# A change to a kernel

A Trainium2 kernel in raw Bass. Each change is traced through the code before it is run; then its result is given, and at the end why.

## The inputs

From the reference program:

~~~python
kernel_name = 'mk_gnn_preln_d4_gnn_r32_c6fd5d'
~~~

The reference program's inputs, by name, type and shape:

~~~text
x: float32 [3125, 64]
src: int32 [103125]
dst: int32 [103125]
edge_attr_64: float32 [103125, 64]
edge_attr_64_n2: float32 [103125, 64]
edge_type_8: int32 [103125]
edge_weight: float32 [103125]
L0_gnn_W_self: float32 [2, 64, 64]
L0_gnn_W_neigh: float32 [2, 64, 64]
L0_gnn_b_neigh: float32 [2, 64]
L1_gnn_a_mu0: float32 [64]
L1_gnn_a_ls0: float32 [64]
L1_gnn_a_mu1: float32 [64]
L1_gnn_a_ls1: float32 [64]
L1_gnn_W0: float32 [64, 64]
L1_gnn_b0: float32 [64]
L1_gnn_W1: float32 [64, 64]
L1_gnn_b1: float32 [64]
L2_gnn_W1l: float32 [64, 320]
L2_gnn_b1l: float32 [320]
L2_gnn_W1r: float32 [64, 320]
L2_gnn_b1r: float32 [320]
L2_gnn_att1: float32 [5, 64]
L2_gnn_bias1: float32 [64]
L2_gnn_W2l: float32 [64, 320]
L2_gnn_b2l: float32 [320]
L2_gnn_W2r: float32 [64, 320]
L2_gnn_b2r: float32 [320]
L2_gnn_att2: float32 [5, 64]
L2_gnn_bias2: float32 [64]
L2_gnn_Wfc: float32 [64, 64]
L2_gnn_bfc: float32 [64]
L3_gnn_W1: float32 [8, 64, 64]
L3_gnn_Q1: float32 [8, 64, 4]
L3_gnn_K1: float32 [8, 64, 4]
L3_gnn_b1: float32 [64]
L3_gnn_W2: float32 [8, 64, 64]
L3_gnn_Q2: float32 [8, 64, 4]
L3_gnn_K2: float32 [8, 64, 4]
L3_gnn_b2: float32 [64]
~~~

## The kernel

This version passes the check below. Parts that the changes do not touch are left out, as marked.

~~~python
import concourse.bass as bass
from concourse import mybir
from concourse.alu_op_type import AluOpType as ALU
from contextlib import ExitStack
F32 = mybir.dt.float32
BF16 = mybir.dt.bfloat16
I32 = mybir.dt.int32
ACT = mybir.ActivationFunctionType
AX = mybir.AxisListType.X
P = 128
N = 3125
E = 103125
D = 64
# ... lines 14 to 30 left out
BANK = 512
R = 8
HA = 5
HR = 4
DR = D // HR
EPS = 1e-5
TINY = 1e-16
SLOPE = 0.2
# ... lines 39 to 41 left out
def build(nc, io, out):
    ctx = ExitStack()
    with ctx:
        phase = [0]
        def sb(name, shape, dt=F32, stack=ctx, side=None):
            return stack.enter_context(nc.sbuf_tensor(f"{name}_{phase[0]}", shape, dt, side=side))
        def pb(name, shape, dt=F32, stack=ctx):
            return stack.enter_context(nc.psum_tensor(f"{name}_{phase[0]}", shape, dt))
        def sem(name):
            return ctx.enter_context(nc.semaphore(name))
        meta = io["edge_fields"]
        chunk_row_dram = nc.dram_tensor("chunk_rows", [3, NS], I32, kind="Internal").ap()
        low_rows = nc.dram_tensor("low_rows", [NG, HALF, C], F32, kind="Internal").ap()
        types_dram = nc.dram_tensor("types", [P, 3, NS], I32, kind="Internal").ap()
        node_table = nc.dram_tensor("node_table", [N, D], F32, kind="Internal").ap()
        xl_rows = nc.dram_tensor("xl_rows", [BN, NB, HA * D + HA], F32, kind="Internal").ap()
        xl_table = nc.dram_tensor("xl_table", [N, HA * D + HA], F32, kind="Internal").ap()
        rel_table = nc.dram_tensor("rel_table", [N * R, D + HR], F32, kind="Internal").ap()
        turned_dram = nc.dram_tensor("onehots_turned", [NG, BN, HALF * P], BF16, kind="Internal").ap()
        onehots_dram = nc.dram_tensor("onehots_kept", [NG, P, HALF * BN], F32, kind="Internal").ap()
        stash_a = nc.dram_tensor("stash_a", [NG, P, HALF * (HA * D + HA)], F32, kind="Internal").ap()
        stash_r = nc.dram_tensor("stash_r", [NG, P, HALF * (D + HR)], F32, kind="Internal").ap()
        X = sb("X", [BN, NB, D])
        H = sb("H", [BN, NB, D])
        ident = sb("ident", [P, P])
        ident_b = sb("ident_b", [P, P], BF16)
        pos = sb("pos", [P, P])
        part = sb("part", [P, 1])
        dloc = sb("dloc", [P, NS])
        rows = sb("rows", [1, 2, NS], I32)
# ... lines 72 to 80 stand in the diff
        early = ExitStack()
# ... lines 82 to 88 stand in the diff
        low_all = sb("low_all", [P, NS], F32, early)
        high_all = sb("high_all", [P, NS], F32, early)
        fifth_all = sb("fifth_all", [P, NS], F32, early)
        dve_step = sem("dve_step")
        steps = [0]
        def link(ins):
            steps[0] += 1
            ins.then_inc(dve_step, 1)
            nc.vector.wait_ge(dve_step, steps[0])
        s_const = sem("constants_made")
        s_dst = sem("dst_loaded")
        s_cnt = sem("counts_made")
        s_sum = sem("counts_summed")
        s_idx = sem("row_indices_made")
        s_rowsT = sem("chunk_rows_turned")
        s_rowsC = sem("chunk_rows_copied")
        s_rowsD = sem("chunk_rows_in_dram")
        s_rowsS = sem("chunk_rows_loaded")
        s_got = sem("meta_gathered")
        s_slotT = sem("slots_turned")
        s_slotA = sem("slots_arranged")
        s_over = sem("low_rows_made")
        s_slotC = sem("slots_copied")
        s_slotD = sem("slots_in_dram")
        s_x = sem("weights_loaded")
        s_rows = sem("x_loaded")
        s_lowD = sem("low_rows_in_dram")
# ... lines 116 to 130 left out
        def norm(act, dve, part_of, st_tiles, scale=None):
# ... lines 132 to 138 left out
            link(v.tensor_reduce(mean[:, :], X[:, :, :], AX, ALU.add))
# ... lines 140 to 142 left out
            link(v.tensor_reduce(var[:, :], sq[:, :, :], AX, ALU.add))
# ... lines 144 to 159 left out
        with st:
# ... lines 161 to 192 left out
                          sb("sq", [BN, NB, D], F32, st), sb("var", [BN, NB], F32, st))
            valid = sb("valid", [P, NT, C], F32, st)
            over = sb("over", [P, NT, C], F32, st)
            lo_i = sb("lo_i", [P, NT, C], I32, st)
            ORDER = (SRC, TYPE, WEIGHT, SRC_TYPE, DLOC, SRC_LO, SRC_HI, SRC_FIFTH)
            def slot_of(slot):
                field = {SRC: 0, TYPE: 2, WEIGHT: 3}
                return fields[:, field[slot], :, :] if slot in field else fin[:, slot, :, :]
            ps_cnt = pb("ps_cnt", [P, BANK], F32, st)
            ps_row = pb("ps_row", [P, BANK], F32, st)
            ps_turn = pb("ps_turn", [P, 2, 2 * BANK], F32, st)
            with nc.Block() as block:
                @block.sync
                def _(sp):
                    sp.dma_start(dst_l[:, :], io["dst"].rearrange("(p k) -> p k", p=EP)).then_inc(s_dst, 16)
                    sp.dma_start(X[:, :, :], io["x"].rearrange("(b p) f -> p b f", p=BN)).then_inc(s_rows, 16)
                    for n, name in enumerate(("L0_gnn_b_neigh", "L1_gnn_b0", "L1_gnn_b1", "L2_gnn_bias1", "L2_gnn_bias2", "L2_gnn_bfc", "L3_gnn_b1", "L3_gnn_b2")):
                        for k in range(2 if n == 0 else 1):
                            v = io[name][k] if n == 0 else io[name]
                            sp.dma_start(bc_n[:, n + (k if n == 0 else 1), :], v.partition_broadcast(BN)).then_inc(s_x, 16)
                    for n, name in enumerate(("L1_gnn_a_mu0", "L1_gnn_a_ls0", "L1_gnn_a_mu1", "L1_gnn_a_ls1")):
                        sp.dma_start(e_ls[:, n, :], io[name].partition_broadcast(P)).then_inc(s_x, 16)
                    for n, name in enumerate(("L2_gnn_b1l", "L2_gnn_b1r", "L2_gnn_b2l", "L2_gnn_b2r")):
                        sp.dma_start(w2[D:D + 1, n, :], io[name].rearrange("(o f) -> o f", o=1)).then_inc(s_x, 16)
                    for n, name in enumerate(("L2_gnn_W1l", "L2_gnn_W1r", "L2_gnn_W2l", "L2_gnn_W2r")):
                        sp.dma_start(w2[0:D, n, :], io[name]).then_inc(s_x, 16)
                    for n in range(2):
# ... lines 220 to 231 stand in the diff
                                     rows7[:, k, :]).then_inc(s_rowsD, 16)
                    sp.wait_ge(s_rowsD, 48)
                    sp.dma_start(rows[0:1, :, :], chunk_row_dram[0:2, :].rearrange("k n -> (k n)").rearrange("(a k n) -> a k n", a=1, k=2)).then_inc(s_rowsS, 16)
                    sp.wait_ge(s_rowsS, 16)
                    write_rows(sp)
                    sp.wait_ge(s_x, 16 * 38)
                    sp.wait_ge(s_over, 1)
                    sp.dma_start(low_rows.rearrange("g q c -> (g q) c").rearrange("(t p) c -> p t c", p=P),
                                 over[:, :, :]).then_inc(s_lowD, 16)
                    sp.wait_ge(s_slotC, NREC + 1)
                    sp.dma_start(types_dram[:, 0:2, :], kept).then_inc(s_slotD, 16)
                    sp.dma_start(types_dram[:, 2, :], fifth_all[:, :].bitcast(I32)).then_inc(s_slotD, 16)
                    sp.wait_ge(s_slotD, 32)
                    sp.wait_ge(s_lowD, 16)
                @block.gpsimd
                def _(pool):
                    nc.gpsimd.iota(pos[:, :], [[1, P]], base=0, channel_multiplier=0,
                                   allow_small_or_imprecise_dtypes=True).then_inc(s_const, 1)
                    nc.gpsimd.iota(part[:, :], [[1, 1]], base=0, channel_multiplier=1,
                                   allow_small_or_imprecise_dtypes=True).then_inc(s_const, 1)
# ... lines 252 to 257 stand in the diff
                                                bass.IndirectOffsetOnAxis(e0i[:, t:t + 1], 0)).then_inc(s_got, 16)
                @block.tensor
                def _(pe):
                    pe.wait_ge(s_const, 4)
                    pe.wait_ge(s_cnt, 1)
                    nc.tensor.matmul(ps_cnt[:, 0:NB + 1], ones[0:EP, :], cnt[:, :], start=True, stop=True).then_inc(s_sum, 1)
                    pe.wait_ge(s_idx, 2)
                    for k in range(3):
                        last = nc.tensor.transpose(ps_row[0:NT, k * P:(k + 1) * P], be[:, k, :], ident[:, :])
                    last.then_inc(s_rowsT, 1)
                    for a, slot in enumerate(ORDER):
                        pe.wait_ge(s_slotA, a + 1)
                        if a >= 2:
                            pe.wait_ge(s_slotC, a - 1)
                        for t in range(NT):
                            last = nc.tensor.transpose(ps_turn[:, a % 2, t * P:(t + 1) * P], slot_of(slot)[:, t, :], ident[:, :])
                        last.then_inc(s_slotT, 1)
                @block.scalar
                def _(act):
                    act.wait_ge(s_rowsT, 1)
                    nc.scalar.activation(rows7[:, :, :], ps_row[0:NT, 0:3 * P].rearrange("t (k c) -> t k c", k=3),
                                         ACT.Copy).then_inc(s_rowsC, 1)
                    norm(act, None, "scalar", norm_tiles)
                    for a, slot in enumerate(ORDER):
                        act.wait_ge(s_slotT, a + 1)
                        dest = (src_all[:, :], kept[:, 0, :], dloc[:, :], weight_all[:, :], low_all[:, :], high_all[:, :],
                                kept[:, 1, :].bitcast(F32), fifth_all[:, :])[slot]
                        nc.scalar.activation(dest, ps_turn[:, a % 2, 0:NS], ACT.Copy).then_inc(s_slotC, 1)
                    act.wait_ge(s_x, 16 * 38)
                    for k in (1, 3):
                        last = nc.scalar.activation(e_ls[:, k, :], e_ls[:, k, :], ACT.Exp)
                    last.then_inc(s_slotC, 1)
                @block.vector
                def _(dve):
                    v = nc.vector
                    dve.wait_ge(s_const, 4)
                    link(v.tensor_scalar(ident[:, :], pos[:, :], part[:, 0:1], None, ALU.is_equal))
                    link(v.tensor_copy(ident_b[:, :], ident[:, :]))
                    dve.wait_ge(s_dst, 16)
                    v.memset(cnt[:, 0:1], 0.0)
                    v.memset(cnt[:, NB:NB + 1], float(E // EP))
                    link(v.tensor_copy(dst_f[:, :], dst_l[:, :]))
                    for b in range(1, NB):
                        link(v.tensor_scalar(cmp_l[:, :], dst_f[:, :], float(BN * b), None, ALU.is_lt, ALU.add,
                                             accum_out=cnt[:, b:b + 1]))
                    v.tensor_copy(t_f[:, 0:1], part[:, 0:1]).then_inc(s_cnt, 1)
                    dve.wait_ge(s_sum, 1)
                    link(v.tensor_copy(first[:, :], ps_cnt[:, 0:NB + 1]))
                    link(v.tensor_tensor(nb[:, :], first[:, 1:NB + 1], first[:, 0:NB], ALU.subtract))
                    link(v.tensor_scalar(t_i[:, :], nb[:, :], float(C - 1), None, ALU.add))
                    link(v.tensor_scalar(t_j[:, :], t_i[:, :], 7, None, ALU.arith_shift_right))
                    link(v.tensor_scalar(nch[:, :], t_j[:, :], 1.0, None, ALU.max))
                    link(v.tensor_tensor_scan(cs[:, :], ones[:, 0:NB], nch[:, :], 0.0, ALU.mult, ALU.add))
                    link(v.tensor_tensor(cs[:, :], cs[:, :], nch[:, :], ALU.subtract))
                    link(v.scalar_tensor_tensor(pad[:, :], cs[:, :], float(C), first[:, 0:NB], ALU.mult, ALU.subtract))
                    v.memset(dpad[:, 0:1], 0.0)
                    link(v.tensor_tensor(dpad[:, 1:NB], pad[:, 1:NB], pad[:, 0:NB - 1], ALU.subtract))
                    link(v.tensor_tensor(cmp[:, :, :], cid[:, :].unsqueeze(2).to_broadcast([P, NT, NB]),
                                         cs[:, :].unsqueeze(1).to_broadcast([P, NT, NB]), ALU.is_ge))
                    link(v.tensor_reduce(be[:, 0, :], cmp[:, :, :], AX, ALU.add))
                    link(v.tensor_scalar(be[:, 0, :], be[:, 0, :], -1.0, None, ALU.add))
                    link(v.tensor_tensor(prod[:, :, :], cmp[:, :, :], dpad[:, :].unsqueeze(1).to_broadcast([P, NT, NB]), ALU.mult))
                    link(v.tensor_reduce(padc[:, :], prod[:, :, :], AX, ALU.add))
                    link(v.tensor_tensor(prod[:, :, :], cmp[:, :, :], nb[:, :].unsqueeze(1).to_broadcast([P, NT, NB]), ALU.mult))
                    link(v.tensor_reduce(endc[:, :], prod[:, :, :], AX, ALU.add))
# ... lines 323 to 342 left out
                    v.scalar_tensor_tensor(fin[:, SRC_TYPE, :, :], a_src, float(R), fields[:, 2, :, :], ALU.mult, ALU.add).then_inc(s_slotA, 1)
# ... lines 344 to 465 left out
                         onehots_dram[bass.ds(K * i + k, 1), :, :].rearrange("o p r -> (o p) r")).then_inc(onehots_in[k].sem, 16)
        def zero_sums(ps, zero, banks):
            for k in range(banks):
                nc.tensor.matmul(ps[:, k * BANK:(k + 1) * BANK], zero[:, 0:P], zero[:, :], start=True, stop=True)
        def sum_chunk(ps_sum, S, j, M, width, at):
            return nc.tensor.matmul(ps_sum[0:BN, bass.ds(at, width)], S[:, j, :], M,
                                    start=False, stop=True, skip_group_check=True)
        def sums(ps_sum, width):
            return ps_sum[0:BN, 0:NB * P].rearrange("p (b f) -> p b f", f=P)[:, :, 0:width]
        def once(name):
            return sem(f"{name}_{phase[0]}")
        dense_ready = Counted("dense_ready")
        after_done = Counted("dense_after_done")
        turned_b = Counted("blocks_turned")
        copied_b = Counted("blocks_copied")
        multiplied_b = Counted("blocks_multiplied")
        taken_b = Counted("blocks_taken")
        xr_taken = Counted("xr_taken")
        def dense(cat, k, pieces, take, before=None, after=None, sp_program=None, between=None, act_between=None, also=None, slices=None):
            phase[0] += 1
            es = ExitStack()
            with es:
                catT = sb("catT", [P, 2, P], F32, es)
                ps_t = pb("ps_t", [P, 2, BANK], F32, es)
                ps_o = pb("ps_o", [P, 2, 2, BANK], F32, es)
                with nc.Block() as block:
                    @block.vector
# ... lines 493 to 498 stand in the diff
                            slices(dve, 0)
                        dve.sem_inc(dense_ready.sem, 1)
                        for b in range(NB):
                            if slices is not None and b % NW == 0 and b + NW < NB:
                                slices(dve, b // NW + 1)
                                dve.sem_inc(dense_ready.sem, 1)
                            dve.wait_ge(multiplied_b.sem, multiplied_b.at(b + 1))
                            take(dve, b, ps_o[0:BN, b % 2, :, :]).then_inc(taken_b.sem, 1)
                            if between is not None:
                                between(dve, b)
                        if after is not None:
                            dve.wait_ge(taken_b.sem, taken_b.at(NB))
                            after(dve)
                            dve.sem_inc(after_done.sem, 1)
                    @block.tensor
                    def _(pe):
                        pe.wait_ge(dense_ready.sem, dense_ready.at(1))
                        def turn(b):
                            if slices is not None and b > 0 and b % NW == 0:
                                pe.wait_ge(dense_ready.sem, dense_ready.at(b // NW + 1))
                            if b >= 2:
                                pe.wait_ge(copied_b.sem, copied_b.at(b - 1))
                            nc.tensor.transpose(ps_t[0:k, b % 2, 0:BN], cat[:, b, :], ident[0:BN, 0:BN]).then_inc(turned_b.sem, 1)
                        turn(0)
                        for b in range(NB):
                            if b + 1 < NB:
                                turn(b + 1)
# ... lines 526 to 530 left out
                            for n, w in enumerate(pieces):
                                last = nc.tensor.matmul(ps_o[0:BN, b % 2, n, 0:w.shape[1]], catT[0:w.shape[0], b % 2, 0:BN], w,
# ... lines 533 to 535 left out
                    def _(act):
                        for b in range(NB):
# ... lines 538 to 540 left out
                            nc.scalar.activation(catT[0:k, b % 2, 0:BN], ps_t[0:k, b % 2, 0:BN], ACT.Copy).then_inc(copied_b.sem, 1)
# ... lines 542 to 576 left out
        def load_low_row(sp, LR, i, k, fetch=FETCH):
# ... lines 578 to 601 left out
        def pick_rows(dve, HI, BR, ps_G, G, i, k, fetch=FETCH, rows_of=None):
# ... lines 603 to 611 left out
            for g in range(fetch):
# ... lines 613 to 617 left out
                v.tensor_reduce(dest[:, g, :], BR[:, (fetch * k + g) % 2, :, :], AX, ALU.add).then_inc(row_picked.sem, 1)
# ... lines 619 to 935 left out
        with ls:
# ... lines 937 to 941 left out
            for l in range(2):
                attribute_sums(AGG, io["edge_attr_64" if l == 0 else "edge_attr_64_n2"], e_ls[:, 2 * l, :], e_ls[:, 2 * l + 1, :], norm_of[:, 1, :])
# ... lines 944 to 949 left out
                def after(dve):
                    v = nc.vector
                    link(v.tensor_reduce(red[:, :], H[:, :, :], AX, ALU.max))
                    link(v.tensor_tensor(H[:, :, :], H[:, :, :], bcd(red[:, :]), ALU.subtract))
                if l == 0:
                    dense(AGG[:, :, :], D, [w1[:, l, :]], take, None, None, write_rows, between)
                    rows_over()
                else:
                    dense(AGG[:, :, :], D, [w1[:, l, :]], take, None, after)
            with nc.Block() as block:
# ... lines 960 to 963 left out
                def _(dve):
                    v = nc.vector
                    dve.wait_ge(exps, 1)
                    link(v.tensor_reduce(red[:, :], H[:, :, :], AX, ALU.add))
# ... lines 968 to 974 left out
        def segments_phase():
            phase[0] += 1
            es = ExitStack()
            with es:
# ... lines 979 to 986 left out
                ps_w = pb("ps_w", [P, BANK], F32, es)
                ends_made, ends_turned, links_made, links_turned, masks_made, masks_stored, products = (once(x) for x in (
                    "ends_made", "ends_turned", "links_made", "links_turned", "masks_made", "masks_stored", "weight_products"))
                with nc.Block() as block:
                    @block.vector
                    def _(dve):
                        v = nc.vector
                        link(v.tensor_copy(ends[:, 0, :, :], key[:, :, 0].unsqueeze(2).to_broadcast([P, NT, HA])))
                        v.tensor_copy(ends[:, 1, :, :], key[:, :, C - 1].unsqueeze(2).to_broadcast([P, NT, HA])).then_inc(ends_made, 1)
                        v.memset(masks[:, CONT, :, 0:1], 0.0)
                        link(v.tensor_tensor(masks[:, CONT, :, 1:C], key[:, :, 1:C], key[:, :, 0:C - 1], ALU.is_equal))
                        link(v.tensor_scalar(masks[:, PEN_L, :, :], masks[:, CONT, :, :], -1.0, -FAR, ALU.add, ALU.mult))
                        v.memset(masks[:, PEN_R, :, C - 1:C], FAR)
                        link(v.tensor_copy(masks[:, PEN_R, :, 0:C - 1], masks[:, PEN_L, :, 1:C]))
                        link(v.tensor_scalar(masks[:, LAST, :, 0:C - 1], masks[:, CONT, :, 1:C], -1.0, 1.0, ALU.mult, ALU.add))
                        dve.wait_ge(ends_turned, 1)
                        link(v.tensor_copy(ends_r[:, :, :], ps_r[0:HA, :, 0:NS]))
                        link(v.tensor_tensor(single[:, :], ends_r[:, 0, :], ends_r[:, 1, :], ALU.is_equal))
                        v.memset(row_m[:, LINK_C, 0:1], 0.0)
                        v.memset(link_n[:, NS - 1:NS], 0.0)
                        link(v.tensor_tensor(row_m[:, LINK_C, 1:NS], ends_r[:, 0, 1:NS], ends_r[:, 1, 0:NS - 1], ALU.is_equal))
                        link(v.tensor_copy(link_n[:, 0:NS - 1], row_m[:, LINK_C, 1:NS]))
                        link(v.tensor_tensor(row_m[:, ROW_C, :], row_m[:, LINK_C, :], single[:, :], ALU.mult))
                        link(v.tensor_scalar(row_m[:, ROW_L, :], row_m[:, ROW_C, :], -1.0, -FAR, ALU.add, ALU.mult))
                        link(v.tensor_scalar(row_m[:, LINK_L, :], row_m[:, LINK_C, :], -1.0, -FAR, ALU.add, ALU.mult))
                        link(v.tensor_scalar(row_m[:, LINK_R, :], link_n[:, :], -1.0, -FAR, ALU.add, ALU.mult))
                        link(v.tensor_tensor(single[:, :], single[:, :], link_n[:, :], ALU.mult))
                        link(v.tensor_scalar(row_m[:, ROW_R, :], single[:, :], -1.0, -FAR, ALU.add, ALU.mult))
                        dve.sem_inc(links_made, 1)
                        dve.wait_ge(links_turned, 1)
                        link(v.tensor_scalar(masks[:, LAST, :, C - 1], ps_c[:, 0:NT * HA].rearrange("p (t h) -> p t h", h=HA)[:, :, 0],
# ... lines 1018 to 1024 stand in the diff
                        for k in range(2):
                            for t in range(NT):
                                last = nc.tensor.transpose(ps_r[0:HA, k, t * P:(t + 1) * P], ends[:, k, t, :], ident[:, :])
                        last.then_inc(ends_turned, 1)
                        for l in range(2):
                            for k in range(2):
                                for r in range(R):
                                    n = ((l * 2 + k) * R + r) * HR
                                    last = nc.tensor.matmul(ps_w[0:D, n:n + HR], w3t[:, l, r, :], kq[:, l, r, k, :], start=True, stop=True)
                        last.then_inc(products, 1)
                        pe.wait_ge(links_made, 1)
                        for t in range(NT):
                            last = nc.tensor.transpose(ps_c[:, t * HA:(t + 1) * HA], link_n[:, t * P:(t + 1) * P], ident[0:HA, 0:HA])
                        last.then_inc(links_turned, 1)
                    @block.sync
                    def _(sp):
                        sp.wait_ge(masks_made, 1)
                        sp.dma_start(masks_dram, masks[:, :, :, :].rearrange("p m t c -> p (m t c)")).then_inc(masks_stored, 16)
                        sp.dma_start(row_masks_dram, row_m[:, :, :].rearrange("p m c -> p (m c)")).then_inc(masks_stored, 16)
            return masks_stored
        sm_masks_in = Counted("masks_loaded")
        sm_turned_in = Counted("scores_turned")
        sm_copied_in = Counted("scores_copied")
        sm_exp_asked = Counted("exps_asked_for")
        sm_exp_made = Counted("exps_made")
        sm_ends_made = Counted("ends_made")
# ... lines 1051 to 1061 left out
        def softmax_phase(SCORE, heads, leaky, with_self, masks):
            phase[0] += 1
            es = ExitStack()
            with es:
# ... lines 1066 to 1081 left out
                with nc.Block() as block:
# ... lines 1083 to 1131 left out
                    def _(dve):
# ... lines 1133 to 1173 left out
                        for h in range(heads):
                            dve.wait_ge(sm_copied_in.sem, sm_copied_in.at(h + 1))
                            if leaky:
                                link(v.scalar_tensor_tensor(A[:, h, :], A[:, h, :], SLOPE, A[:, h, :], ALU.mult, ALU.max))
# ... lines 1178 to 1243 left out
        def pair_scores(SCORE, XR, l, masks):
            phase[0] += 1
            FA = HA * D
            GW = FA + HA
            PW = FA + 2 * HA
# ... lines 1249 to 1253 left out
            with es:
                IDX = sb("index", [P, K, HALF], I32, es)
                G = sb("gathered_rows", [P, U, GW], F32, es)
# ... lines 1257 to 1259 left out
                Z = sb("z", [P, ZB, QD, GW], F32, es)
# ... lines 1261 to 1263 left out
                with nc.Block() as block:
                    @block.sync
                    def _(sp):
                        def turn(i, last_turn):
                            for k in range(K):
                                stash_group(sp, G, GW, stash_a, i, k)
# ... lines 1270 to 1284 left out
                    def _(pool):
# ... lines 1286 to 1289 left out
                        gather_loop(pool, G, GW, xl_table, IDX, added_and_stashed)
# ... lines 1291 to 1308 left out
                    def _(act):
# ... lines 1310 to 1317 left out
                        def turn(i, last_turn):
                            for m in range(PT):
                                act.wait_ge(dest_made.sem, dest_made.at(PT * i + m + 1))
                                nc.scalar.activation(SCORE[:, bass.ds(i * U + 2 * m, 2), HA:2 * HA], ps_Z[:, m % 2, :, GW:PW],
# ... lines 1322 to 1333 left out
                    def _(dve):
                        v = nc.vector
                        def add(i, p):
# ... lines 1337 to 1341 left out
                            for e in range(2):
                                j = QD * p + 2 * e
                                dve.wait_ge(self_kept.sem, self_kept.at(2 * n + e + 1))
                                v.tensor_tensor(Z[:, p % ZB, 2 * e:2 * e + 2, :], G[:, j:j + 2, :], ps_Z[:, e, :, 0:GW], ALU.add).then_inc(z_made.sem, 1)
                        def weigh(i, p):
                            i, p = i + p // QT, p % QT
                            z = Z[:, p % ZB, :, 0:FA]
                            dve.wait_ge(z_made.sem, z_made.at(2 * (QT * i + p + 1)))
                            v.scalar_tensor_tensor(z, z, 0.0, ps_att[:, 0:FA].unsqueeze(1).to_broadcast([P, QD, FA]), ALU.max, ALU.mult).then_inc(mult_made.sem, 1)
                        def reduce(i, p):
                            dve.wait_ge(mult_made.sem, mult_made.at(QT * i + p + 1))
                            v.tensor_reduce(RED[:, p % 2, :, :], Z[:, p % ZB, :, 0:FA].rearrange("p c (h f) -> p c h f", f=D), AX, ALU.add).then_inc(reduced.sem, 1)
                        def score(i, p):
                            dve.wait_ge(reduced.sem, reduced.at(QT * i + p + 1))
                            v.tensor_tensor(SCORE[:, bass.ds(i * U + QD * p, QD), 0:HA], RED[:, p % 2, :, :], Z[:, p % ZB, :, FA:GW], ALU.add).then_inc(scored.sem, 1)
# ... lines 1357 to 1364 left out
                        link(v.tensor_scalar(ps_att[:, 0:FA], att_bc[:, l, :], 1.0 - SLOPE, None, ALU.mult))
# ... lines 1366 to 1381 left out
        def relation_scores(SCORE, XQ, src_type, types, fifths, l, masks):
            phase[0] += 1
            FR = D + HR
            ONE = 1
            LAST_J = HALF - ONE
            es = ExitStack()
            with es:
                IDX = sb("index", [P, K, HALF], I32, es)
                G = sb("gathered_rows", [P, U, FR], F32, es)
                ST = sb("onehots_turned", [P, U, P], BF16, es)
                T1 = sb("onehots_type", [P, K, HALF, 3 * R], F32, es)
                PQ = sb("picked", [P, K, HALF, 3 * R, HR], F32, es)
                thrice = sb("types_thrice", [P, 3 * R], F32, es)
                RED = sb("query_scores", [P, K, HALF, HR], F32, es)
                LR = sb("low_rows", [P, K, P], F32, es)
                OT = sb("low_onehots", [P, K, ONE, FIVE, P], BF16, es)
                HI = sb("fifth_onehots", [P, K, ONE, FIVE], F32, es)
                HP = sb("table_parts", [BN, 3, FIVE, D, FIVE], BF16, es)
                rest = sb("table_rest", [BN, FIVE, D, FIVE], F32, es)
                BR = sb("rows_by_feature", [P, 2, D, FIVE], F32, es)
                XF = sb("fetched_rows", [P, 2, D], F32, es)
                XT = sb("fetched_turned", [D, 2, P], F32, es)
                WB = sb("rows_by_type", [P, FR, R], F32, es)
                QH = HALF // 2
                QW = 3 * R * HR
                ps_Q = pb("ps_Q", [P, 2, BANK], F32, es)
                ps_G = pb("ps_G", [P, 2, BANK], F32, es)
# ... lines 1409 to 1416 stand in the diff
                        def turn(i, last_turn):
                            for k in range(K):
                                chunks_free(sp, i, k)
                                load_turned(sp, ST, i, k)
                                if not last_turn:
                                    load_low_row(sp, LR, i + 1, k, ONE)
                        for k in range(K):
                            load_low_row(sp, LR, 0, k, ONE)
                        load_masks(sp, masks)
                        with sp.Fori(0, TURNS - 1) as i:
                            turn(i, False)
                        turn(TURNS - 1, True)
                        for c in stashed:
                            sp.wait_ge(c.sem, c.at(16 * TURNS))
                    @block.gpsimd
                    def _(pool):
                        gather_loop(pool, G, FR, rel_table, IDX, rows_free, LAST_J)
                    @block.tensor
                    def _(pe):
                        def turn_rows(i, k):
                            i, k = i + k // K, k % K
                            n = K * i + k
                            pe.wait_ge(row_picked.sem, row_picked.at(n + 1))
                            pe.sem_inc(pe_seen, 1)
                            pe.wait_ge(rows_kept.sem, rows_kept.at(n))
                            pe.sem_inc(pe_seen, 1)
                            nc.tensor.transpose(ps_X[0:D, 0:P], XF[:, k % 2, :], ident[:, :]).then_inc(rows_turned.sem, 1)
                        def rows_by_type(i, k):
# ... lines 1445 to 1448 left out
                            nc.tensor.matmul(ps_W[:, 0:D * R], XT[:, k % 2, :], by_type, start=True, stop=True)
                            nc.tensor.matmul(ps_W[:, D * R:FR * R], XT[:, k % 2, :], keys_by_type, start=True, stop=True).then_inc(typed_made.sem, 1)
# ... lines 1451 to 1508 left out
                    def _(dve):
                        v = nc.vector
                        def types_at(i, k):
                            i, k = i + k // K, k % K
                            v.tensor_tensor(T1[:, k, :, :], thrice[:, :].unsqueeze(1).to_broadcast([P, HALF, 3 * R]),
                                            types[:, bass.ds(i * U + HALF * k, HALF)].unsqueeze(2).to_broadcast([P, HALF, 3 * R]), ALU.is_equal).then_inc(leaky_made.sem, 1)
                        def pick_type(i, k):
# ... lines 1516 to 1520 left out
                            v.tensor_tensor(WB[:, :, :], ps_W[:, 0:FR * R].rearrange("p (f r) -> p f r", r=R),
                                            T1[:, k, LAST_J, 0:R].unsqueeze(1).to_broadcast([P, FR, R]), ALU.mult).then_inc(typed_picked.sem, 1)
# ... lines 1523 to 1525 left out
                            v.tensor_reduce(G[:, HALF * k + LAST_J, :], WB[:, :, :], AX, ALU.add).then_inc(row_typed.sem, 1)
# ... lines 1527 to 1530 left out
                        def turn(i, last_turn):
                            for k in range(K):
# ... lines 1533 to 1535 left out
                                v.tensor_tensor(PQ[:, k, :, :, :].rearrange("p (b c) x h -> p b (c x) h", b=2),
                                                ps_Q[:, :, 0:QH * QW].rearrange("p b (x h) -> p b x h", h=HR),
                                                T1[:, k, :, :].rearrange("p (b c) x -> p b (c x)", b=2).unsqueeze(3).to_broadcast([P, 2, QH * 3 * R, HR]),
                                                ALU.mult).then_inc(mult_made.sem, 1)
                                dve.wait_ge(mult_made.sem, mult_made.at(n + 1))
                                v.tensor_reduce(RED[:, k, :, :], PQ[:, k, :, :, :].rearrange("p c x h -> p c h x"), AX, ALU.add).then_inc(reduced.sem, 1)
# ... lines 1542 to 1556 left out
                        link(v.tensor_copy(thrice[:, :].rearrange("p (s r) -> p s r", r=R), pos[:, 0:R].unsqueeze(1).to_broadcast([P, 3, R])))
# ... lines 1558 to 1697 left out
                        c.over(GROUPS)
                    act_multiplied.over(AO * GROUPS)
                    for c in onehots_in:
                        c.over(16 * LT)
                else:
                    onehot_made.over(GROUPS)
        until_stored = ExitStack()
        masks_stored = segments_phase()
        early.close()
        norm_phase()
        hold, own_rows = None, None
        for l in range(2):
            FA = HA * D
            GW = FA + HA
            PW = FA + 2 * HA
            ls = ExitStack()
            with ls:
                phase[0] += 1
                SCORE = sb("score", [P, NS, 2 * HA], F32, ls)
                xs = ExitStack()
                with xs:
                    XR = sb("xr", [BN, NB * PW], F32, xs)
                    XRv = XR[:, :].rearrange("p (b f) -> p b f", f=PW)
                    BG = 5
                    xt = ExitStack()
                    with xt:
                        XLg = sb("xl", [BN, 2, BG, GW], F32, xt)
# ... lines 1725 to 1740 stand in the diff
                                dve.wait_ge(xl_stored, 32 * (g - 1))
                            return nc.vector.tensor_copy(XLg[:, g % 2, b % BG, :], ps[:, 0, 0:GW])
                        def take_xr(act, b, ps_o):
                            for of in (b - 1, b) if b == NB - 1 else (b - 1,) if b > 0 else ():
                                act.wait_ge(multiplied_b.sem, multiplied_b.at(of + 1))
                                nc.scalar.activation(XRv[:, of, 0:GW], ps_o[0:BN, of % 2, 1, 0:GW], ACT.Copy).then_inc(xr_taken.sem, 1)
                        def between(dve, b):
                            if b % BG != BG - 1:
                                return
                            v = nc.vector
                            g = b // BG
                            xl, xr = XLg[:, g % 2, :, :], XRv[:, g * BG:(g + 1) * BG, :]
                            dve.wait_ge(xr_taken.sem, xr_taken.at(b + 1))
                            dve.wait_ge(taken_b.sem, taken_b.at(b + 1))
                            link(v.tensor_tensor(TMP[:, :, :], xl, xr[:, :, 0:GW], ALU.add))
                            link(v.scalar_tensor_tensor(TMP[:, :, 0:FA], TMP[:, :, 0:FA], 0.0, att_l[:, :].unsqueeze(1).to_broadcast([BN, BG, FA]), ALU.max, ALU.mult))
                            link(v.tensor_reduce(own_red[:, :, :], TMP[:, :, 0:FA].rearrange("p b (h f) -> p b h f", f=D), AX, ALU.add))
                            link(v.tensor_tensor(xr[:, :, GW:PW], own_red[:, :, :], TMP[:, :, FA:GW], ALU.add))
                        def store(sp, l=l):
                            if l == 0:
                                sp.wait_ge(masks_stored, 32)
                            for g in range(NB // BG):
                                if g >= 1:
                                    sp.wait_ge(xl_stored, 32 * g)
                                sp.wait_ge(taken_b.sem, taken_b.at((g + 1) * BG))
                                sp.dma_start(xl_table.rearrange("(b p) f -> p b f", p=BN)[:, g * BG:(g + 1) * BG, :], XLg[:, g % 2, :, :]).then_inc(xl_stored, 16)
                                sp.dma_start(xl_rows[:, g * BG:(g + 1) * BG, :], XLg[:, g % 2, :, :]).then_inc(xl_stored, 16)
                            sp.wait_ge(xl_stored, 32 * (NB // BG))
                        dense(H[:, :, :], D, [WA[:, 0, :], WA[:, 1, :]], take, before, None, store, between, take_xr, xr_taken,
# ... lines 1770 to 1782 left out
                XL = sb("xl_again", [BN, NB, GW], F32, hold, "right")
# ... lines 1784 to 1787 left out
                shared_sums(SUM, SCORE, HA, GW, stash_a, True, load_xl)
                phase[0] += 1
                def own_rows(dve, g, SUM=SUM, XL=XL, lone=lone, xl_back=xl_back, l=l):
# ... lines 1791 to 1796 left out
                    heads = XL[:, some, 0:FA].rearrange("p b (h f) -> p b h f", f=D)
# ... lines 1798 to 1811 left out
        with AGG_s:
# ... lines 1813 to 1817 left out
            dense(H[:, :, :], D, [wfc[:, :]], take, None, after, load_types, slices=own_rows)
        hold.close()
        norm_phase()
        for l in range(2):
            FR = D + HR
            ls = ExitStack()
            with ls:
                phase[0] += 1
                SCORE = sb("score", [P, NS, HR], F32, ls)
                xs = ExitStack()
                with xs:
                    XQ = sb("query_parts", [BN, NB * 3 * R * HR], BF16, xs)
                    XQv = XQ[:, :].rearrange("p (b s f) -> p b s f", s=3, f=R * HR)
                    xt = ExitStack()
                    with xt:
                        T3 = sb("rel_rows", [BN, NB, R, FR], F32, xt)
                        Q3 = sb("queries", [BN, NB * R * HR], F32, xt)
                        Q3v = Q3[:, :].rearrange("p (b f) -> p b f", b=NB)
                        rel_stored = once("rel_stored")
                        def take(dve, b, ps, T3=T3, Q3v=Q3v):
                            v = nc.vector
                            v.tensor_copy(T3[:, b, :, 0:D], ps[:, 0, :].rearrange("p (r f) -> p r f", f=D))
                            v.tensor_copy(T3[:, b, :, D:FR], ps[:, 1, 0:R * HR].rearrange("p (r h) -> p r h", h=HR))
                            return v.tensor_copy(Q3v[:, b, :], ps[:, 1, R * HR:2 * R * HR])
# ... lines 1842 to 1851 left out
                        def store(sp, T3=T3, rel_stored=rel_stored):
                            for g in range(NB // NW):
                                sp.wait_ge(taken_b.sem, taken_b.at(NW * (g + 1)))
                                sp.dma_start(rel_table.rearrange("(b p r) w -> p b (r w)", p=BN, r=R)[:, NW * g:NW * (g + 1), :],
                                             T3[:, NW * g:NW * (g + 1), :, :].rearrange("p b r w -> p b (r w)")).then_inc(rel_stored, 16)
                            sp.wait_ge(rel_stored, 16 * (NB // NW))
                        dense(H[:, :, :], D, [w3[:, l, :, :].rearrange("p r f -> p (r f)"), wkq[:, l, :, :, :].rearrange("p k r h -> p (k r h)")],
# ... lines 1859 to 1862 left out
                softmax_phase(SCORE, HR, True, False, masks)
                kept.close()
                SUM = sb("sums", [BN, NB, D + HR], F32, ls)
                shared_sums(SUM, SCORE, HR, FR, stash_r, False)
                with nc.Block() as block:
                    @block.vector
                    def _(dve):
# ... lines 1870 to 1872 left out
                        link(v.tensor_tensor(H[:, :, :].rearrange("p b (h f) -> p b h f", h=HR), SUM[:, :, 0:D].rearrange("p b (h f) -> p b h f", h=HR),
                                             SUM[:, :, D:].unsqueeze(3).to_broadcast([BN, NB, HR, DR]), ALU.mult))
# ... lines 1875 to 1885 left out
_INS = ['x', 'src', 'dst', 'edge_attr_64', 'edge_attr_64_n2', 'edge_type_8', 'edge_weight', 'L0_gnn_W_self', 'L0_gnn_W_neigh', 'L0_gnn_b_neigh', 'L1_gnn_a_mu0', 'L1_gnn_a_ls0', 'L1_gnn_a_mu1', 'L1_gnn_a_ls1', 'L1_gnn_W0', 'L1_gnn_b0', 'L1_gnn_W1', 'L1_gnn_b1', 'L2_gnn_W1l', 'L2_gnn_b1l', 'L2_gnn_W1r', 'L2_gnn_b1r', 'L2_gnn_att1', 'L2_gnn_bias1', 'L2_gnn_W2l', 'L2_gnn_b2l', 'L2_gnn_W2r', 'L2_gnn_b2r', 'L2_gnn_att2', 'L2_gnn_bias2', 'L2_gnn_Wfc', 'L2_gnn_bfc', 'L3_gnn_W1', 'L3_gnn_Q1', 'L3_gnn_K1', 'L3_gnn_b1', 'L3_gnn_W2', 'L3_gnn_Q2', 'L3_gnn_K2', 'L3_gnn_b2']
_TURNED = ('L0_gnn_W_self', 'L0_gnn_W_neigh', 'L3_gnn_W1', 'L3_gnn_W2')
def kernel(**inputs):
# ... lines 1889 to 1893 left out
    arrays, io = {}, {}
    def give(name, a):
        a = _np.ascontiguousarray(a)
        arrays[f"in_{name}_dram"] = a
        io[name] = nc.dram_tensor(f"in_{name}_dram", a.shape, _mybir.dt.from_np(a.dtype), kind="ExternalInput").ap()
# ... lines 1899 to 1912 left out
    build(nc, io, out)
    r = _run(nc, [arrays], core_ids=[0])
    return r.results[0]["out_0_dram"]
~~~

## The check

Each version is built for the chip and then run in the instruction-level simulator with its race detector on. The run must end, and the outputs must be finite and agree with the reference within bounds. A version can fail by a data race, a semaphore race, a deadlock, NaN or inf, wrong values, a read of memory that it has not written, or a refusal by the build. The simulator fills memory that was never written with NaN and refuses most reads of bytes that still belong to an earlier tile.

## Change 1, to the kernel above

~~~diff
--- before.py
+++ after.py
@@ -72,9 +72,9 @@
         bc_n = sb("bc_n", [BN, 9, D])
         att_bc = sb("att_bc", [P, 2, HA * D])
         w2 = sb("w2", [D + 1, 4, HA * D])
-        wfc = sb("wfc", [D, D])
-        w3 = sb("w3", [D, 2, R, D])
-        wkq = sb("wkq", [D, 2, 2, R, HR])
+        wfc = sb("wfc", [P, D])
+        w3 = sb("w3", [P, 2, R, D])
+        wkq = sb("wkq", [P, 2, 2, R, HR])
         deg_in = sb("deg_in", [BN, NB])
         deg_out = sb("deg_out", [BN, NB])
         src_all = sb("src_all", [P, NS], I32)
@@ -82,7 +82,7 @@
         key = sb("key", [P, NT, C], F32, early)
         e_ls = sb("e_ls", [P, 4, D], F32, early)
         w0 = sb("w0", [P, 2, D], F32, early)
-        w1 = sb("w1", [D, 2, D], F32, early)
+        w1 = sb("w1", [P, 2, D], F32, early)
         w3t = sb("w3t", [D, 2, R, D], F32, early)
         kq = sb("kq", [D, 2, R, 2, HR], F32, early)
         weight_all = sb("weight_all", [P, NS], F32, early)
@@ -220,12 +220,12 @@
                         sp.dma_start(att_bc[:, n, :], io[f"L2_gnn_att{n + 1}"].rearrange("h f -> (h f)").partition_broadcast(P)).then_inc(s_x, 16)
                         sp.dma_start(w0[0:D, n, :], io["L0_gnn_W_self_T"][n]).then_inc(s_x, 16)
                         sp.dma_start(w0[D:P, n, :], io["L0_gnn_W_neigh_T"][n]).then_inc(s_x, 16)
-                        sp.dma_start(w1[:, n, :], io[f"L1_gnn_W{n}"]).then_inc(s_x, 16)
-                        sp.dma_start(w3[:, n, :, :], io[f"L3_gnn_W{n + 1}"].rearrange("r i o -> i r o")).then_inc(s_x, 16)
+                        sp.dma_start(w1[0:D, n, :], io[f"L1_gnn_W{n}"]).then_inc(s_x, 16)
+                        sp.dma_start(w3[0:D, n, :, :], io[f"L3_gnn_W{n + 1}"].rearrange("r i o -> i r o")).then_inc(s_x, 16)
                         sp.dma_start(w3t[:, n, :, :], io[f"L3_gnn_W{n + 1}_T"].rearrange("r i o -> i r o")).then_inc(s_x, 16)
                         sp.dma_start(kq[:, n, :, 0, :], io[f"L3_gnn_K{n + 1}"].rearrange("r i o -> i r o")).then_inc(s_x, 16)
                         sp.dma_start(kq[:, n, :, 1, :], io[f"L3_gnn_Q{n + 1}"].rearrange("r i o -> i r o")).then_inc(s_x, 16)
-                    sp.dma_start(wfc[:, :], io["L2_gnn_Wfc"]).then_inc(s_x, 16)
+                    sp.dma_start(wfc[0:D, :], io["L2_gnn_Wfc"]).then_inc(s_x, 16)
                     sp.wait_ge(s_rowsC, 1)
                     for k in range(3):
                         sp.dma_start(chunk_row_dram[k, :].rearrange("(t c) -> t c", t=NT),
@@ -252,6 +252,8 @@
                     nc.gpsimd.iota(cid[:, :], [[P, NT]], base=0, channel_multiplier=1,
                                    allow_small_or_imprecise_dtypes=True).then_inc(s_const, 1)
                     nc.gpsimd.memset(ones[:, :], 1.0).then_inc(s_const, 1)
+                    for w in (w1[D:P, :, :], w3[D:P, :, :, :], wkq[D:P, :, :, :, :], wfc[D:P, :]):
+                        nc.gpsimd.memset(w, 0.0)
                     pool.wait_ge(s_idx, 1)
                     for t in range(NT):
                         pool.indirect_dma_start(got[:, t, :, :].rearrange("p c a -> p (c a)"), None, meta,
@@ -493,6 +495,8 @@
                     def _(dve):
                         if before is not None:
                             before(dve)
+                        if k < P:
+                            link(nc.vector.memset(catT[:, :, :], 0.0))
                         if also is not None:
                             link(nc.vector.memset(catT[k:k + 1, :, :], 1.0))
                         if slices is not None:
@@ -1018,7 +1022,7 @@
                                              -1.0, 1.0, ALU.mult, ALU.add))
                         dve.sem_inc(masks_made, 1)
                         dve.wait_ge(products, 1)
-                        link(v.tensor_copy(wkq[:, :, :, :, :].rearrange("p l k r h -> p (l k r h)"), ps_w[0:D, 0:4 * R * HR]))
+                        link(v.tensor_copy(wkq[0:D, :, :, :, :].rearrange("p l k r h -> p (l k r h)"), ps_w[0:D, 0:4 * R * HR]))
                     @block.tensor
                     def _(pe):
                         pe.wait_ge(ends_made, 1)
@@ -1409,8 +1413,8 @@
                 ps_W = pb("ps_W", [P, 2 * BANK], F32, es)
                 ps_X = pb("ps_X", [P, BANK], F32, es)
                 ids = pb("ps_ids", [P, BANK], F32, es)
-                by_type = w3[:, l, :, :].rearrange("i r f -> i f r")
-                keys_by_type = wkq[:, l, 0, :, :].rearrange("i r h -> i h r")
+                by_type = w3[0:D, l, :, :].rearrange("i r f -> i f r")
+                keys_by_type = wkq[0:D, l, 0, :, :].rearrange("i r h -> i h r")
                 with nc.Block() as block:
                     @block.sync
                     def _(sp):
@@ -1725,16 +1729,17 @@
                         TMP = sb("own_z", [BN, BG, GW], F32, xt)
                         own_red = sb("own_red", [BN, BG, HA], F32, xt)
                         att_l = sb("att_above", [BN, FA], F32, xt)
-                        WA = sb("weights_att", [D + 1, 2, GW], F32, xt)
+                        WA = sb("weights_att", [P, 2, GW], F32, xt)
                         xl_stored = once("xl_stored")
                         def before(dve):
                             v = nc.vector
                             link(v.tensor_scalar(att_l[:, :], att_bc[0:BN, l, :], 1.0 - SLOPE, None, ALU.mult))
+                            link(v.memset(WA[:, :, :], 0.0))
                             for k in range(2):
-                                link(v.tensor_copy(WA[:, k, 0:FA], w2[:, 2 * l + k, :]))
-                                link(v.tensor_tensor(TMP[0:D + 1, 0, 0:FA], WA[:, k, 0:FA], att_bc[0:D + 1, l, :], ALU.mult))
-                                link(v.tensor_reduce(WA[:, k, FA:GW], TMP[0:D + 1, 0, 0:FA].rearrange("p (h f) -> p h f", f=D), AX, ALU.add))
-                                link(v.tensor_scalar(WA[:, k, FA:GW], WA[:, k, FA:GW], SLOPE, None, ALU.mult))
+                                link(v.tensor_copy(WA[0:D + 1, k, 0:FA], w2[:, 2 * l + k, :]))
+                                link(v.tensor_tensor(TMP[0:D + 1, 0, 0:FA], WA[0:D + 1, k, 0:FA], att_bc[0:D + 1, l, :], ALU.mult))
+                                link(v.tensor_reduce(WA[0:D + 1, k, FA:GW], TMP[0:D + 1, 0, 0:FA].rearrange("p (h f) -> p h f", f=D), AX, ALU.add))
+                                link(v.tensor_scalar(WA[0:D + 1, k, FA:GW], WA[0:D + 1, k, FA:GW], SLOPE, None, ALU.mult))
                         def take(dve, b, ps):
                             g = b // BG
                             if b % BG == 0 and g >= 2:
~~~

### Trace

1. The hunks, in order.
- `wfc`, `w3`, `wkq`: partition count goes from D = 64 to P = 128; free sizes unchanged.
- `w1`: `[D, 2, D]` becomes `[P, 2, D]`.
- The sync loads of `w1`, `w3`, `wfc` now write rows `0:D`; still one `s_x` increment of 16 each.
- GpSimd gains four memsets to 0.0 of rows `D:P` of `w1`, `w3`, `wkq`, `wfc`, with no increment.
- `dense`, vector: when `k < P`, a linked memset of the whole `catT` (`[P, 2, P]` fp32), before the ones row.
- `segments_phase`: the copy from `ps_w` writes `wkq[0:D]`.
- `relation_scores`: `by_type` and `keys_by_type` slice rows `0:D`.
- Layer 2: `WA` becomes `[P, 2, GW]`; `before` memsets it whole, then fills rows `0:D + 1`.

2. Space. A tensor reserves its bytes on all 128 partitions whatever its partition count. Bytes per partition stay the same: `w3` 2·8·64·4 = 4096, `wkq` 2·2·8·4·4 = 512, `wfc` 256, `w1` 512, `WA` 2·325·4 = 2600. No tensor is added, so SBUF and PSUM totals stand.

3. DMA shapes and counts. `w1[0:D, n, :]` is 64×64, `w3[0:D, n, :, :]` is 64×8×64, `wfc[0:D, :]` is 64×64: the same shapes as before. The count behind `16 * 38`: biases 2 + 7 = 9, `e_ls` 4, `w2` bias rows 4, `w2` weights 4, the `n` loop 8 × 2 = 16, `wfc` 1, total 38. It agrees with `sp.wait_ge(s_x, 16 * 38)`.

4. Do the GpSimd memsets overlap the loads? The memsets write partitions 64..127; the DMAs write 0..63 of `w1`, `w3` and `wfc`. The bytes are disjoint, so these need no order between them. The operands are SBUF, fp32, start partition 64, 64 partitions: legal for GpSimd. Among themselves they name four different tensors. Their neighbours on the queue are `memset(ones)` before and the indirect DMAs after, which touch `got`, `meta` and `e0i`, none of the four.

5. Who reads rows 64..127, and what orders that read after the memsets? The matmul in `dense` takes `catT[0:w.shape[0], b % 2, 0:BN]` and `w`. The callers pass `w1[:, l, :]`, `wfc[:, :]`, `w3[:, l, :, :]`, `wkq[:, l, :, :, :]` unsliced, so `w.shape[0]` is now 128 and TensorE reads the zeroed rows. The memsets carry no `then_inc`; `s_const` reaches 4 with `memset(ones)`, which precedes them, so that wait does not cover them. `s_got` is incremented by DMAs issued later on the same queue, and issue order is not completion, so it is not counted as cover. What remains is the end of the first `with nc.Block() as block:`; every reader sits in a later block, each `dense` opening its own. The Trainium skill does not say what a block's end guarantees.

6. The printed lines do show what this kernel gets from a block boundary. The last vector instruction of `segments_phase`, the copy into `wkq`, is followed only by `link`, a wait on the vector engine's own `dve_step`. TensorE reads `wkq` blocks later with `pe.wait_ge(dense_ready.sem, ...)` and nothing naming that copy. In the first block, the DMA writes to `w1` are waited for only by sync and scalar (`s_x`), and no printed TensorE line waits on `s_x`. `early.close()` also frees memory for reuse with no semaphore. So boundaries order engines against each other. The open question is whether a boundary also covers an instruction with no increment and no wait after it. The printed `v.memset(dpad[:, 0:1], 0.0)` kind is covered by a later linked instruction, which is a different case. The GpSimd memsets are followed on their queue by DMAs only. This stays a possible race, not a certain one.

7. The `catT` memset. `link` increments `dve_step` on completion and makes vector wait, so the memset has finished before `memset(catT[k:k + 1, :, :], 1.0)` (row 64, same bytes, also linked) and before `dve.sem_inc(dense_ready.sem, 1)`. Does ScalarE's write `catT[0:k, b % 2, 0:BN]` race with it? For b = 0, TensorE runs `pe.wait_ge(dense_ready.sem, dense_ready.at(1))`, then the transpose, which increments `turned_b`. The scalar waits are in lines 538 to 540, left out; the copy reads `ps_t` written by that transpose and so must follow it. For b = 1 the slot is 1, for a middle b = 12 slot 0, for the last block slot (NB − 1) % 2; all transposes come after the same wait. Rows 64..127 are never rewritten, so they hold 0 (or 1.0 in row 64 when `also` is set) on every trip.

8. Values in `dense`. With K = 128 and k = 64 the sum gains rows 64..127: 0 × 0 for `w1`, `wfc`, `w3`, `wkq`. No NaN enters, since both operands were written: `catT` by step 7 over all 128 rows, both slots, and the weights by the memsets. The layer-0 call presumably uses `w0` with k = P, where the memset is skipped; that call is left out, and `w0` is unchanged. Output slices use `w.shape[1]`: 64, 512, 64 and 325, unchanged and at most 512, one bank each. The start and stop flags (line 533) are left out and untouched.

9. `WA`. `link(v.memset(WA[:, :, :], 0.0))` completes before the linked copy into `WA[0:D + 1, k, 0:FA]`. For k = 0 and 1, columns 0..319 come from `w2[:, 2 * l + k, :]` (65 rows), columns 320..324 from the reduce and scale. All operands start at partition 0. The matmul reads 128 rows: 0..63 data × weights, row 64 ones × bias (`also` is `xr_taken` here), rows 65..127 zero × zero. `before(dve)` runs ahead of the `dense_ready` increment, so TensorE's read is ordered. `WA` is allocated anew for l = 1 and memset anew.

10. `wkq` in `segments_phase`. The destination `wkq[0:D]` flattens to 64 × 128, matching `ps_w[0:D, 0:4 * R * HR]` = 64 × 128. It leaves rows 64..127 alone, so no write-after-write with the GpSimd memset arises.

11. `relation_scores`. `XT` is `[D, 2, P]`, 64 partitions; `by_type` and `keys_by_type` are cut to 64 rows, so both matmuls into `ps_W` keep K = 64. Any other use of these four weights in lines left out cannot be checked; the printed uses are all either sliced or pass through `dense`. `w1` lives on the `early` stack until `early.close()`, long after its memset.

12. Weighing. No certain fault was found: space, DMA counts, shapes and values all close. The riskiest new access is TensorE's read of rows 64..127 of `w1`, `w3`, `wkq` and `wfc`, written by GpSimd memsets without an increment; what closes it is the end of the first `with nc.Block() as block:`, the same boundary that step 6 found ordering the other weights. Should that boundary not cover them, a data race would come first, at the layer-1 `dense`. A stray unsliced use in omitted lines, refused at build, ranks below. The forecast is that the version passes.

Verdict before the run: it passes the check (chance of passing: 82 in 100).

### Result

The version failed with a data race.

~~~text
RaceCondition: Serialization hazard (Pool instruction with Q7 core 4 writing SBUF partitions 64-79 then Pool instruction with Q7 core 0 writing SBUF partitions 64-79): the earlier instruction is Pool instruction #9 and engine Pool is only synchronized with Pool instructions through #4 when the current instruction issues; two Q7 cores both reading, or both writing, the same 16 SBUF partitions at the same time can corrupt data and hang the Pool engine (seen on trn2 hardware). Make the Pool engine wait for the earlier instruction's completion before it issues the current one.
Earlier instruction:
I-123 :  PL Memset out=[dt.float32@ones_0_set:[[128, 128], [1, 128]]] mode=Const constant=1065353216  update:S[constants_made]++1
Current instruction:
I-124 :  PL Memset out=[dt.float32@w1_0_set+8192:[[128, 64], [1, 128]]] mode=Const constant=0 
~~~

## Trying a fix

The message pairs `memset(ones[:, :], 1.0)` (Pool #9, I-123) with the first added memset, of `w1[D:P, :, :]` (I-124). The Q7 cores are counted from the operand's start partition. `ones` starts at 0, so core 4 writes partitions 64-79; `w1[D:P]` starts at 64, so core 0 writes 64-79. Different tensors do not help: step 4 compared bytes, not cores. Pool is synchronized only through #4, as no wait follows the earlier fills. The added loop set this off. Pool has to wait for `s_const` at 4, the three iotas included. The four added memsets share one mapping, but a later Pool instruction from partition 0 would meet the same hazard, and TensorE reads the rows. Their completion therefore also needs counting, and Pool is the place to wait.

~~~diff
--- before.py
+++ after.py
@@ -253,6 +253,8 @@
                                    allow_small_or_imprecise_dtypes=True).then_inc(s_const, 1)
                     nc.gpsimd.memset(ones[:, :], 1.0).then_inc(s_const, 1)
+                    pool.wait_ge(s_const, 4)
                     for w in (w1[D:P, :, :], w3[D:P, :, :, :], wkq[D:P, :, :, :, :], wfc[D:P, :]):
-                        nc.gpsimd.memset(w, 0.0)
+                        nc.gpsimd.memset(w, 0.0).then_inc(s_const, 1)
+                    pool.wait_ge(s_const, 8)
                     pool.wait_ge(s_idx, 1)
                     for t in range(NT):
~~~

Three iotas and `memset(ones)` bring `s_const` to 4, so all have finished before core 0 writes 64-79. The padding memsets raise it to 8, and Pool leaves them behind only when complete. The waits for 4 on vector and tensor stay safe: increments 5 to 8 follow the four they count. Remaining risks are a left-out use of `s_const` or of a widened weight, and a fault in the later `dense` calls that this one hid. Chance of passing: 85 in 100.

The patched version passed the check.

The run confirms that `pool.wait_ge(s_const, 4)` removes the reported pair; the patched version was not run on a chip. This cures the fault and keeps the zero rows on GpSimd. The increments and `pool.wait_ge(s_const, 8)` were not tested alone, so "Their completion therefore also needs counting" is not proven. Given up is any overlap of the padding memsets with the earlier Pool fills and, through the second wait, with the gathers.

## Why change 1 failed

The message gives the rule: two Q7 cores must not both read, or both write, the same 16 SBUF partitions at once. Before the change, the printed whole-tensor slices of the iotas and `memset(ones)` start at partition 0, so each core kept the same partitions from one fill to the next and no wait was needed. The Trainium skill, "GPSIMD Engine Reference", agrees that consecutive Pool instructions are no barrier between cores. The message reports corruption and hangs on trn2; a chip was not run.

The trace in hindsight. Step 4 went wrong: "Their neighbours on the queue are `memset(ones)` before and the indirect DMAs after, which touch `got`, `meta` and `e0i`, none of the four." It named the right neighbour and noted "start partition 64", then assumed that different tensors on one queue need no order. That shift of start partition, with no `pool.wait_ge` before it, called for asking which cores write 64-79.

Step 12 ranked TensorE's read of the unsignalled memsets as the first race; the failure comes earlier, in the first block. The patched version counts those memsets and waits for them on Pool, so the runs do not settle whether the block's end alone would have covered them.

Step 6's "followed on their queue by DMAs only" omits `pool.wait_ge(s_idx, 1)`, though that wait does not cover the memsets. Its `wkq` example does not show a boundary at work either: vector increments `dense_ready` only after the `link` wait on that copy, so TensorE's wait on `dense_ready` already orders its read behind the copy. Its `w1` example need not show one either: ScalarE waits for `s_x` in the first block before any of its `copied_b` increments in `dense`, and TensorE waits on `copied_b`, though any wait ahead of the first matmul would stand in left-out lines. The count of 38 and the byte sizes hold.

To carry over. When a change adds a GpSimd compute instruction, compare its start partition with that of every earlier GpSimd compute instruction that Pool has not yet waited for. Where the two put different Q7 cores on the same 16 partitions, both reading or both writing, Pool needs a wait for the earlier one's completion, even when the tensors differ.
